# A change to a kernel

A Trainium2 kernel in raw Bass. Each change is traced through the code before it is run; then its result is given, and at the end why.

## The inputs

From the reference program:

~~~python
kernel_name = 'mk_adj_resnorm_d4_adj_r2_cb04d1'
~~~

The reference program's inputs, by name, type and shape:

~~~text
x: float32 [5000, 128]
adj: float32 [5000, 5000]
L0_gnn_h0: float32 [5000, 128]
L0_gnn_y: float32 [5000, 16]
L1_gnn_W1: float32 [64, 128]
L1_gnn_W2: float32 [64, 64]
L1_gnn_W3: float32 [64, 128]
L1_gnn_U1: float32 [2, 128, 128]
L1_gnn_U2: float32 [2, 128, 128]
L1_gnn_ln_g: float32 [128]
L1_gnn_ln_b: float32 [128]
L2_gnn_W: float32 [128, 128]
L2_gnn_a_l: float32 [4, 32]
L2_gnn_a_r: float32 [4, 32]
L2_gnn_bias: float32 [128]
L3_gnn_W: float32 [128, 128]
L3_gnn_a: float32 [256, 1]
L3_gnn_w_ih: float32 [384, 128]
L3_gnn_w_hh: float32 [384, 128]
L3_gnn_b_ih: float32 [384]
L3_gnn_b_hh: float32 [384]
~~~

## The kernel

This version passes the check below. Parts that the changes do not touch are left out, as marked.

~~~python
from contextlib import ExitStack
import concourse.bass as bass
from concourse import mybir
F32 = mybir.dt.float32
BF16 = mybir.dt.bfloat16
I32 = mybir.dt.int32
ALU = mybir.AluOpType
ACT = mybir.ActivationFunctionType
AX = mybir.AxisListType
N = 5000
F = 128
P = 125
NB = N // P
FA = F + 1
GC = 4
GW = GC * P
NG = NB // GC
PIECES = 5
PC = NB // PIECES
CLASSES = 16
ATT = 64
# ... lines 22 to 30 left out
VW = NB * FA
VA, VB, VC, VD = 0, VW, 2 * VW, 3 * VW
XT = 4 * VW
KT = XT + N
EB = KT + N
RING = EB + 2 * N
SCR = RING + N
ARENA = SCR + N // 2
V2W = NB * H * DA
O2 = V2W
ERB = 2 * V2W
HB = ERB + H * N
HALF = N // 2
# ... lines 44 to 56 stand in the diff
    with ExitStack() as ctx:
        arena = ctx.enter_context(nc.sbuf_tensor("arena", [128, ARENA], F32))
        ident = ctx.enter_context(nc.sbuf_tensor("ident", [128, 128], F32))
        wt = ctx.enter_context(nc.sbuf_tensor("wt", [128, 2300], F32))
        turned = ctx.enter_context(nc.sbuf_tensor("turned", [P, 2, GW], F32))
        cols = ctx.enter_context(nc.sbuf_tensor("cols", [128, 416], F32))
        icols = ctx.enter_context(nc.sbuf_tensor("icols", [128, 8], I32))
        pair = ctx.enter_context(nc.sbuf_tensor("pair", [128, 2 * NB * H], F32))
        chosen = ctx.enter_context(nc.sbuf_tensor("chosen", [128, DEPTH, ATT + 2], F32))
        row_ids = ctx.enter_context(nc.sbuf_tensor("row_ids", [128, 4], I32))
        ps = ctx.enter_context(nc.psum_tensor("ps", [128, 8, 512], F32))
# ... lines 68 to 73 left out
        def spread(row):
# ... lines 75 to 94 left out
        ONES, TOTALS = wt[0:P, 1664:1664 + P], wt[0:P, 1800:1800 + F]
        reached, lifted = pair[0:P, 0:NB * H], pair[0:P, NB * H:2 * NB * H]
        s_filled = ctx.enter_context(nc.semaphore("bank_filled"))
        s_emptied = ctx.enter_context(nc.semaphore("bank_emptied"))
# ... lines 99 to 102 left out
        with nc.semaphore("s_zero") as s_zero, nc.semaphore("s_x") as s_x, nc.semaphore("s_id") as s_id, \
                nc.Block() as block:
            @block.gpsimd
            def _(g):
                g.memset(ident[:, :], 0.0).then_inc(s_zero, 1)
                g.wait_ge(s_zero, 1)
                g.affine_select(out=ident[:, :], in_=ident[:, :], compare_op=ALU.not_equal, fill=1.0,
# ... lines 110 to 112 left out
            def _(sp):
                sp.dma_start(nodes(VA, FA)[:, :, 0:F], nat(x)).then_inc(s_x, 16)
# ... lines 115 to 128 left out
            def _(v):
                v.memset(nodes(VA, FA)[:, :, F:FA], 1.0)
                v.memset(cols[:, :], 0.0)
                v.drain()
        with ExitStack() as c0:
            sem = lambda n: c0.enter_context(nc.semaphore("l0_" + n))
            SLOTS, QUAD = 5, 4
            PER = NB // QUAD
            QUADS = NG * PER
            QW = QUAD * GW
            loaded = [sem(f"loaded{q}") for q in range(SLOTS)]
            s_gram, s_weights, s_abs, s_added = sem("gram"), sem("weights"), sem("abs"), sem("added")
            s_agg, s_norm, s_agg_kept, s_norm_kept = sem("agg"), sem("norm"), sem("agg_kept"), sem("norm_kept")
            ring = rows(EB, SLOTS * QW, 128)
            quad = lambda q: ring[0:P, (q % SLOTS) * QW:(q % SLOTS + 1) * QW]
            mags = lambda q: rows(VD + (q % 2) * QW, QW)
            mag_sum = lambda s: rows(VB + (s % 2) * QW, QW)
# ... lines 146 to 148 left out
            block = c0.enter_context(nc.Block())
            @block.sync
            def _(sp):
                for q in range(QUADS):
# ... lines 153 to 156 left out
                    sp.dma_start(ring[:, (q % SLOTS) * QW:(q % SLOTS + 1) * QW],
                                 adj_wide[s * 128:(s + 1) * 128, i * QW:(i + 1) * QW])\
                      .then_inc(loaded[q % SLOTS], 16)
            @block.tensor
            def _(pe):
# ... lines 162 to 169 left out
                def aggregate(q):
# ... lines 171 to 174 left out
                    for k in range(QUAD):
                        c = i * QUAD + k
                        mm = pe.matmul(agg(s), nodes(VA, FA)[:, c, 0:F], quad(q)[:, k * GW:(k + 1) * GW],
                                       start=(c == 0), stop=(c == NB - 1))
                    mm.then_inc(s_agg, 1)
                def sum_weights(s):
# ... lines 181 to 183 left out
                    for c in range(GC):
                        for k in range(QUAD):
                            at = k * GW + c * P
                            mm = pe.matmul(norm(s)[:, c:c + 1], mag_sum(s)[:, at:at + P],
                                           nodes(VA, FA)[:, 0, F:FA], start=(k == 0), stop=(k == QUAD - 1))
                    mm.then_inc(s_norm, 1)
# ... lines 190 to 198 left out
            def _(v):
                def weights(q):
                    v.wait_ge(loaded[q % SLOTS], 16 * (q // SLOTS + 1))
# ... lines 202 to 222 left out
            def _(a):
                def keep(s):
                    a.wait_ge(s_agg, (s + 1) * PER)
                    a.activation(rows(KT + s * GW, GW, F), agg(s), ACT.Copy).then_inc(s_agg_kept, 1)
                    a.wait_ge(s_norm, s + 1)
                    a.activation(stat[:, s * GC:(s + 1) * GC], norm(s), ACT.Copy).then_inc(s_norm_kept, 1)
# ... lines 229 to 236 left out
        with nc.semaphore("l0_back") as s_back, nc.semaphore("l0_copied") as s_copied, nc.Block() as block:
            @block.tensor
            def _(pe):
                for g in range(NG):
                    if g >= 2:
                        pe.wait_ge(s_copied, g - 1)
                    for c in range(GC):
                        o = (g * GC + c) * P
                        mm = pe.transpose(ps[0:P, g % 2, c * F:(c + 1) * F], rows(KT + o, P, F), ident[:, :])
                    mm.then_inc(s_back, 1)
            @block.scalar
            def _(a):
                for g in range(NG):
                    a.wait_ge(s_back, g + 1)
                    a.activation(nodes(VB, FA)[:, g * GC:(g + 1) * GC, 0:F],
                                 ps[0:P, g % 2, :].rearrange("p (c f) -> p c f", c=GC), ACT.Copy)\
                     .then_inc(s_copied, 1)
        def finish_layer(name, prepare, scratch_at, target):
            with nc.semaphore(name + "_var") as s_var, nc.semaphore(name + "_std") as s_std, \
                    nc.semaphore(name + "_done") as s_done, nc.semaphore(name + "_out") as s_out, \
# ... lines 257 to 273 left out
        def residual0(v):
            norm = stat[:, 0:NB]
            agg, x0, h = (nodes(at, FA)[:, :, 0:F] for at in (VB, VA, VC))
# ... lines 277 to 289 left out
        finish_layer("l0", residual0, VD, VA)
        def transposed(src, width, dst):
            past = banks["used"]
            banks["used"] += NG
            with nc.Block() as block:
                @block.tensor
                def _(pe):
                    for g in range(NG):
                        if g >= 2:
                            pe.wait_ge(s_emptied, past + g - 1)
                        for c in range(GC):
                            mm = pe.transpose(ps[0:F, g % 2, c * P:(c + 1) * P],
                                              nodes(src, width)[:, g * GC + c, 0:F], ident[0:P, 0:P])
                        mm.then_inc(s_filled, 1)
                @block.scalar
                def _(a):
                    for g in range(NG):
                        a.wait_ge(s_filled, past + g + 1)
                        a.activation(rows(dst + g * GW, GW, F), ps[0:F, g % 2, 0:GW], ACT.Copy)\
                         .then_inc(s_emptied, 1)
        def keys_at(g):
            half = ATT * (g % 2)
            return arena[half:half + ATT, KT + g // 2 * GW:KT + (g // 2 + 1) * GW]
# ... lines 313 to 315 left out
        def keys_and_queries(name):
            with nc.semaphore(name + "_p") as s_p, nc.semaphore(name + "_v") as s_v, \
                    nc.semaphore(name + "_q") as s_q, nc.Block() as block:
# ... lines 319 to 332 left out
                def _(a):
                    for g in range(NG):
                        a.wait_ge(s_p, g + 1)
                        a.activation(keys_at(g), ps[0:ATT, 0, 0:GW], ACT.Copy)\
                         .then_inc(s_v, 1)
                        a.activation(half_q, ps[0:ATT, 1, 0:GW], ACT.Copy).then_inc(s_v, 1)
                        a.wait_ge(s_q, g + 1)
                        a.activation(queries_at(g), ps[0:ATT, 2, 0:GW], ACT.Copy).then_inc(s_v, 1)
        own_queries = arena[0:P, EB:EB + NB * (ATT + 2)].rearrange("p (b f) -> p b f", b=NB)
        places = rows(SCR, NB).bitcast(I32)
        def keys_and_arranged_queries(name):
            with ExitStack() as c3:
                sem = lambda n: c3.enter_context(nc.semaphore(f"{name}_{n}"))
                s_first, s_key, s_half, s_second = sem("first"), sem("key"), sem("half"), sem("second")
                s_own, s_step, s_sum, s_ids, s_zero = sem("own"), sem("step"), sem("sum"), sem("ids"), sem("zero")
# ... lines 348 to 353 left out
                block = c3.enter_context(nc.Block())
# ... lines 355 to 364 left out
                def _(pe):
                    for g in range(NG):
# ... lines 367 to 378 left out
                        for c in range(GC):
                            mm = pe.matmul(ps[0:P, 3 + g % 2, c * ATT:(c + 1) * ATT], half_q[:, c * P:(c + 1) * P],
                                           wt[0:ATT, 128:192], start=True, stop=True)
                        mm.then_inc(s_second, 1)
# ... lines 383 to 389 left out
                def _(a):
                    for g in range(NG):
                        a.wait_ge(s_first, 2 * g + 1)
                        a.activation(keys_at(g), ps[0:ATT, g % 2, 0:GW], ACT.Copy).then_inc(s_key, 1)
# ... lines 394 to 396 left out
                        a.activation(half_q, ps[0:ATT, 2, 0:GW], ACT.Copy).then_inc(s_half, 1)
                        a.wait_ge(s_second, g + 1)
                        a.activation(own_queries[:, g * GC:(g + 1) * GC, 0:ATT],
                                     ps[0:P, 3 + g % 2, 0:GC * ATT].rearrange("p (c f) -> p c f", c=GC), ACT.Copy)\
                         .then_inc(s_own, 1)
                @block.vector
                def _(v):
# ... lines 404 to 437 left out
                    v.tensor_tensor(behind, behind, spot, ALU.subtract)
                    v.drain()
                    v.tensor_tensor(behind, behind, light, ALU.mult)
                    v.drain()
                    v.tensor_tensor(spot, spot, behind, ALU.add)
# ... lines 443 to 449 stand in the diff
                s_max, s_exp, s_kept = sem("max"), sem("exp"), sem("kept")
                s_cand, s_link = sem("cand"), sem("link")
                s_turn, s_taken, s_used, s_out = sem("turn"), sem("taken"), sem("used"), sem("out")
                if arranged:
# ... lines 454 to 464 stand in the diff
                ring = rows(RING, N)
                work = [rows(EB, N), rows(EB + N, N), rows(XT, N)]
                query = [[wt[half:half + ATT, at:at + P] for half in (0, ATT)] for at in (960, 1085, 1210)]
                CANDS = 8 * N // span
                cands = [wt[0:P, 1336:1336 + CANDS], pair[0:P, 0:CANDS], cols[0:P, 80:80 + CANDS]]
                neg_max = [cols[0:P, 400 + k:401 + k] for k in range(DEPTH)]
                total = [cols[0:P, 404 + k:405 + k] for k in range(DEPTH)]
                windows = wt[0:P, 1656:1656 + CANDS]
                flags = wt[0:P, 1976:1980]
                zeros = wt[0:P, 1980:1980 + WINDOW]
                merged, mergedT = wt[0:32, 2024:2056], wt[0:32, 2056:2088]
                vals = wt[0:P, 2100:2100 + WINDOW]
                sums = wt[0:P, 2124:2125 + WINDOW]
                limits = wt[0:P, 2150:2150 + WINDOW]
                counts = wt[0:P, 2174:2174 + WINDOW]
                needles = wt[0:P, 2198:2198 + WINDOW]
# ... lines 481 to 485 left out
                bank_logit = [ps[0:P, k, 0:GW] for k in (2, 3, 6, 7)]
                freed = [NG - 2, NG - 1, NG - 4, NG - 3] + [g - 4 for g in range(4, NG)]
                acc_attend = ps[0:P, 4, 0:FA]
                acc_spread = ps[0:P, 5, 0:FA]
                query_turned = ps[0:ATT, 4, 2 * P:3 * P]
                spread_from, spread_to = (VA, VC), (VC, VA)
                block = c1.enter_context(nc.Block())
                @block.sync
                def _(sp):
                    def adjacency(n):
                        r = n % NB
                        for q in range(PIECES):
                            if n:
                                sp.wait_ge(s_spread, (n - 1) * PIECES + q + 1)
                            sp.dma_start(ring[:, q * 1000:(q + 1) * 1000],
                                         adj_tiles[r * P:(r + 1) * P, q * 1000:(q + 1) * 1000])\
                              .then_inc(loaded[q], 16)
                    def chosen_rows(b):
                        if b == 0:
                            sp.wait_ge(s_placed, 16 * NB)
                        if b >= DEPTH:
                            sp.wait_ge(s_query_turned, b - DEPTH + 1)
                            sp.wait_ge(s_ids, b - DEPTH + 1)
# ... lines 509 to 521 stand in the diff
                            chosen_rows(b + DEPTH)
                        if spreads:
                            for n in in_block(b):
                                adjacency(n)
                if arranged:
                    @block.gpsimd
                    def _(gp):
# ... lines 529 to 531 left out
                        def read_ids(b):
                            k = b % DEPTH
                            gp.wait_ge(chosen_in[k], 16 * (b // DEPTH + 1))
                            if b >= DEPTH:
                                gp.wait_ge(s_scattered, 16 * (b - DEPTH + 1))
                            gp.tensor_copy(row_ids[0:P, k:k + 1], chosen[0:P, k, ATT:ATT + 1]).then_inc(s_ids, 1)
                        def scatter(b):
                            k = b % DEPTH
                            gp.wait_ge(s_ids, b + 1)
                            gp.wait_ge(s_out, b + 2)
                            gp.indirect_dma_start(out=att_saved, out_offset=bass.IndirectOffsetOnAxis(ap=row_ids[0:P, k:k + 1], axis=0),
                                                  in_=nodes(raw_attend, FA)[:, b, :], in_offset=None).then_inc(s_scattered, 16)
                        read_ids(0)
                        read_ids(1)
                        for b in range(NB):
                            if b + 2 < NB:
                                read_ids(b + 2)
                            scatter(b)
# ... lines 550 to 561 stand in the diff
                            j = (g * GC + c) * P
                            mm = pe.transpose(banks_turn[:, g % 2, c * P:(c + 1) * P],
                                              work[b % DEPTH][:, j:j + P], ident[0:P, 0:P])
                        mm.then_inc(s_turn, 1)
                    def multiply(b, g):
                        pe.wait_ge(s_taken, b * NG + g + 3)
                        for c in range(GC):
                            j = g * GC + c
# ... lines 570 to 576 stand in the diff
                        for g in range(NG):
# ... lines 578 to 599 stand in the diff
                            pe.wait_ge(s_out, b - 2)
                        if b >= 1:
                            pe.wait_ge(s_query, 2 * b)
# ... lines 603 to 609 stand in the diff
                            turn_query(b)
                        logits(b)
                    if spreads:
                        for n in range(ahead_of_logits, first_in[0]):
                            diffuse(n)
# ... lines 615 to 623 stand in the diff
                                diffuse(n)
                    attend(NB - 1)
                @block.scalar
                def _(a):
                    a.sem_inc(s_copied, NG)
                    a.sem_inc(s_taken, 2)
                    a.sem_inc(s_out, 1)
                    def set_query(b):
                        if arranged:
                            a.wait_ge(s_query_turned, b + 1)
                            source = query_turned
                        else:
# ... lines 636 to 659 stand in the diff
                    def keep_diffused(n):
                        a.wait_ge(s_diffused, n + 1)
                        r = n % NB
# ... lines 663 to 669 stand in the diff
                        copy_logits(b)
                    exponentials(0)
                    if spreads:
                        for n in range(ahead_of_logits, first_in[0]):
                            keep_diffused(n)
# ... lines 675 to 690 stand in the diff
                        small[:, 0:1], small[:, 1:2], small[:, 2:4], small[:, 4:5], small[:, 5:6],
                        small[:, 6:7], small[:, 7:8])
                    lo, hi = small[:, 2:3], small[:, 3:4]
                    halves, mid, mass = small[:, 8:10], small[:, 10:11], small[:, 11:12]
                    is_low, is_high = icols[0:P, 0:1], icols[0:P, 1:2]
# ... lines 696 to 699 left out
                    ordinal = small[:, 24:24 + WINDOW]
                    is_open = flags[0:P, 0:1].bitcast(I32)
                    verdicts, dropped_count, dropped = small[:, 48:54], small[:, 54:55], windows[:, 0:8 * rounds]
# ... lines 703 to 705 left out
                    v.memset(zeros, 0.0)
                    v.memset(vals, 0.0)
                    v.memset(verdicts, 0.0)
                    for k in range(WINDOW):
                        v.memset(ordinal[:, k:k + 1], float(k + 1))
# ... lines 711 to 717 stand in the diff
                        ahead["next"] += 1
                    def highest(par):
                        v.tensor_reduce(neg_max[par], cands[par], AX.X, ALU.max, negate=True)\
                         .then_inc(s_max, 1)
                    def link(instruction):
                        if ahead["next"] < CHUNKS:
                            instruction.then_inc(s_link, 1)
                            ahead["links"] += 1
                    def settle():
                        if ahead["next"] < CHUNKS:
                            one_maximum()
# ... lines 729 to 734 stand in the diff
                        settle()
                    def gather_flags():
                        for n, at in enumerate((32, 64, 96)):
                            height = min(32, P - at)
                            link(v.tensor_copy(flags[0:height, n + 1:n + 2], flags[at:at + height, 0:1]))
# ... lines 740 to 745 left out
                        while ahead["next"] < CHUNKS:
# ... lines 747 to 765 left out
                    def search(par):
                        w, cand = work[par], cands[par]
                        link(v.tensor_scalar(goal, total[par], TOP_P, None, ALU.mult))
                        link(v.tensor_scalar(cut, total[par], (1 - TOP_P) * (1 - 1e-3) / N * steps[0], None,
# ... lines 770 to 773 left out
                        for k, f in enumerate(steps):
                            mass_above(cand, windows, cut, mass)
                            if k + 1 < len(steps):
                                f2 = steps[k + 1]
# ... lines 778 to 782 left out
                        f = steps[-1]
# ... lines 784 to 798 left out
                        for r in range(1, rounds):
# ... lines 800 to 803 left out
                        least_kept(goal, 8 * rounds)
                        link(v.tensor_scalar(verdicts[:, 4:5], vals[:, 8 * rounds - 1:8 * rounds], found, 2.0,
                                             ALU.is_ge, ALU.mult))
                        link(v.scalar_tensor_tensor(out=dropped, in0=sums[:, 0:8 * rounds], scalar=goal,
                                                    in1=vals[:, 0:8 * rounds], op0=ALU.is_ge, op1=ALU.mult))
                        settle()
                        link(v.scalar_tensor_tensor(out=counts[:, 0:8 * rounds], in0=dropped, scalar=found,
                                                    in1=zeros[:, 0:8 * rounds], op0=ALU.is_ge, op1=ALU.max,
# ... lines 812 to 814 left out
                    def judge():
# ... lines 816 to 820 left out
                        if rounds > 1:
# ... lines 822 to 829 left out
                    def bisect(values, out_, aim):
# ... lines 831 to 836 left out
                        split_at_mid(values, out_, aim)
                    def split_at_mid(values, out_, aim):
                        mass_above(values, out_, mid, mass)
# ... lines 840 to 846 left out
                    def candidates_up_to_hi(w, cand):
                        for half in range(2):
# ... lines 849 to 852 left out
                            for c in range(HALF // span):
                                at = 8 * (half * HALF // span + c)
                                v.max(cand[:, at:at + 8], scratch[:, c * span:(c + 1) * span])
# ... lines 856 to 936 left out
                    def keep(par):
                        w = work[par]
# ... lines 939 to 941 left out
                        if rounds > 1:
# ... lines 943 to 945 left out
                        with v.If(ties > 0):
                            at = 8 if rounds > 1 else 0
                            v.match_replace(w, needles[:, at:at + 8], w, 0.0)
                            v.drain()
                            with v.If(ties > 1):
                                drop_ties(w)
                    def step(b, u, tag, then, more_blocks=True, hinted=True):
                        w, cand = work[u], cands[u]
                        plain, opened = f"{name}_{tag}_plain", f"{name}_{tag}_open"
# ... lines 955 to 961 stand in the diff
                        v.wait_ge(s_exp, b + 1)
# ... lines 963 to 970 stand in the diff
                        with on_vector(opened):
                            mass_above(cand, windows, hi, base)
                            with v.Fori(0, REFINE_ROUNDS[0]):
                                second = worst()
                                with v.If(second > 2):
# ... lines 976 to 980 left out
                        then.enter_context(on_vector(plain))
                        keep(u)
                        v.drain().then_inc(s_kept, 1)
                    def scale_spread():
                        raw, degree = nodes(VC, FA), stat[:, 0:NB]
                        v.wait_ge(s_diff_kept, NB)
# ... lines 987 to 993 left out
                    ROUND = 4 * DEPTH
                    straight = ROUND if spreads else 0
                    ROUNDS = (NB - 1 - straight) // ROUND
                    ahead.update(par=0, next=0)
                    v.wait_ge(s_copied, 2 * NG)
                    for _ in range(CHUNKS):
                        one_maximum()
                    v.drain()
                    highest(0)
                    v.drain()
                    with ExitStack() as then:
                        for b in range(straight):
                            if b == scaled_at:
                                scale_spread()
                            step(b, b % DEPTH, f"block{b}", then, hinted=b > 8)
                        v.br(name + "_rounds")
                    nc.switch_bb(name + "_rounds")
                    with v.Fori(0, ROUNDS) as k:
                        with ExitStack() as then:
                            for u in range(ROUND):
                                step(k * ROUND + (u + straight), u % DEPTH, f"round{u}", then)
                            v.br(name + "_round_end")
                        nc.switch_bb(name + "_round_end")
                    with ExitStack() as then:
                        for b in range(straight + ROUNDS * ROUND, NB):
                            step(b, b % DEPTH, f"block{b}", then, more_blocks=b + 1 < NB)
                        v.br(name + "_over")
                    nc.switch_bb(name + "_over")
        def mix_in(name, h_at, terms):
            with nc.semaphore(name + "_m") as s_m, nc.semaphore(name + "_a") as s_a, nc.Block() as block:
                @block.tensor
                def _(pe):
                    for g in range(NG):
                        if g >= 2:
                            pe.wait_ge(s_a, g - 1)
                        for c in range(GC):
                            o = (g * GC + c) * P
                            z = ps[0:P, g % 2, c * F:(c + 1) * F]
                            for n, (at, weights) in enumerate(terms):
                                mm = pe.matmul(z, rows(at + o, P, F), wt[0:F, weights:weights + F],
                                               start=(n == 0), stop=(n == len(terms) - 1))
                        mm.then_inc(s_m, 1)
# ... lines 1036 to 1047 left out
        def copy_stage(name, pairs):
            with nc.semaphore(name + "_c") as s_c, nc.Block() as block:
# ... lines 1050 to 1062 left out
                    t = nodes(at, FA)[:, :, 0:F]
                    v.tensor_tensor(t, t, per_row(r), ALU.mult)
                    v.memset(nodes(at, FA)[:, :, F:FA], 1.0)
                    v.drain()
            vector_stage(body)
# ... lines 1068 to 1078 stand in the diff
            transposed(VB, FA, XT)
            transposed(VA, FA, EB)
            transposed(VD, FA, EB + N)
            copy_stage("l1b", [(nodes(VB, FA)[:, :, 0:F], nat(x_saved)), (nodes(VC, FA)[:, :, 0:F], nat(x_saved))])
            mix_in("l1m", VB, [(KT, 192), (XT, 448), (EB, 192 + F), (EB + N, 448 + F)])
            with nc.semaphore("l1_var") as s_var, nc.semaphore("l1_std") as s_std, nc.Block() as block:
                @block.vector
                def _(v):
                    y = nodes(VB, FA)[:, :, 0:F]
                    layer_norm(v, y, nodes(VD, F), stat, s_var, s_std, 1)
                    v.tensor_tensor(y, y, spread(wt[0:P, 704:832]), ALU.mult)
                    v.drain()
                    v.tensor_tensor(y, y, spread(wt[0:P, 832:960]), ALU.add)
# ... lines 1092 to 1096 left out
            finish_layer("l1f", lambda v: (v.tensor_tensor(
                nodes(VA, FA)[:, :, 0:F], nodes(VB, FA)[:, :, 0:F], nodes(VC, FA)[:, :, 0:F], ALU.add),
                v.drain()), VD, VA)
        def shift_terms(name, heads, width, values):
            with nc.semaphore(name + "_v") as s_v, nc.semaphore(name + "_t") as s_t, \
                    nc.semaphore(name + "_e") as s_e, nc.Block() as block:
                n = NB * heads
                per_head = cols[0:P, 400:400 + heads]
                highest = cols[0:heads, 404:405]
# ... lines 1106 to 1110 left out
                def _(v):
# ... lines 1112 to 1114 left out
                    v.tensor_reduce(highest, ps[0:heads, 0, 0:P], AX.X, ALU.max)
                    v.drain()
                    v.tensor_scalar(diagonal, ident[0:heads, 0:heads], highest, None, ALU.mult)
# ... lines 1118 to 1127 left out
                    split = values.rearrange("p b (h d) -> p b h d", h=heads)
# ... lines 1129 to 1133 left out
                def _(pe):
                    pe.wait_ge(s_v, 1)
                    pe.transpose(ps[0:heads, 0, 0:P], per_head, ident[0:P, 0:P]).then_inc(s_t, 1)
# ... lines 1137 to 1144 left out
        def source_rows(name, heads, weights, hT, dst):
            with nc.semaphore(name + "_m") as s_m, nc.semaphore(name + "_e") as s_e, nc.Block() as block:
# ... lines 1147 to 1164 left out
        def attend_l2():
            with ExitStack() as c2:
                sem = lambda n: c2.enter_context(nc.semaphore(f"l2_{n}"))
                SLOTS, WSLOTS, PASS = 3, 6, 2 * GW
                PAIRS = NB // 2
                loaded = [sem(f"loaded{q}") for q in range(SLOTS)]
                s_looped, s_open, s_weight = sem("looped"), sem("open"), sem("weight")
                s_used, s_kept, s_back, s_out = sem("used"), sem("kept"), sem("back"), sem("out")
# ... lines 1173 to 1180 left out
                loops_before = lambda n: sum(1 for m in range(n + 1) for c in (2 * (m % PAIRS), 2 * (m % PAIRS) + 1)
                                             if c // 8 == m // PAIRS)
                block = c2.enter_context(nc.Block())
                @block.sync
                def _(sp):
                    for n in range(5 * PAIRS):
# ... lines 1187 to 1189 left out
                        for g in range(2):
                            sp.dma_start(slot(n)[:, g, :, :].rearrange("p c w -> p (c w)"),
                                         adj_wide[(2 * r + g) * 128:(2 * r + g + 1) * 128,
                                                  2 * k * GW:(2 * k + 2) * GW]).then_inc(loaded[n % SLOTS], 16)
                @block.gpsimd
                def _(gp):
                    for n in range(5 * PAIRS):
                        r, k = divmod(n, PAIRS)
                        for c in (2 * k, 2 * k + 1):
# ... lines 1199 to 1202 left out
                            gp.wait_ge(loaded[n % SLOTS], 32 * (n // SLOTS + 1))
                            gp.tensor_tensor(own, own, ident[0:P, 0:P], ALU.add).then_inc(s_looped, 1)
                @block.scalar
                def _(a):
                    def open_entries(n):
                        a.wait_ge(loaded[n % SLOTS], 32 * (n // SLOTS + 1))
# ... lines 1209 to 1213 left out
                    def keep_pass(r):
                        for q in range(4):
# ... lines 1216 to 1218 left out
                            a.activation(sums[:, q * GW:(q + 1) * GW], ps[:, q, 0:GW], ACT.Copy).then_inc(s_kept, 1)
                    def keep_nodes(r):
                        for q in range(4):
# ... lines 1222 to 1224 left out
                            a.activation(out_view[:, b:b + GC, 2 * pr:2 * pr + 2, :],
                                         ps[0:P, 4 + q, :].rearrange("p (c t f) -> p c t f", c=GC, t=2)[:, :, :, 0:DA],
                                         ACT.Copy).then_inc(s_out, 1)
# ... lines 1228 to 1251 left out
                def _(pe):
                    def weigh(r, c, pr):
                        m = (r * NB + c) * H + 2 * pr
                        pe.wait_ge(s_weight, m + 2)
                        for g in range(2):
# ... lines 1257 to 1259 left out
                            for t in range(2):
                                at = (c * H + 2 * pr + t) * DA
                                mm = pe.matmul(ps[64 * t:64 * t + 64, q, 0:GW], flat_v[:, at:at + 64],
                                               weight(m + t)[:, g * GW:(g + 1) * GW],
                                               start=(c == 0), stop=(c == NB - 1))
                        mm.then_inc(s_used, 1)
                    def turn_back(r):
                        for q in range(4):
# ... lines 1268 to 1270 left out
                            for c in range(GC):
                                mm = pe.transpose(ps[0:P, 4 + q, c * 128:(c + 1) * 128],
                                                  sums[:, q * GW + c * P:q * GW + (c + 1) * P], ident[:, :])
                            mm.then_inc(s_back, 1)
# ... lines 1275 to 1281 left out
        def attend_l3(v_at, src_at, out_at):
            with ExitStack() as c2:
                sem = lambda n: c2.enter_context(nc.semaphore(f"l3_{n}"))
                SLOTS, WSLOTS = 6, 8
                PAIRS = NB // 2
                loaded = [sem(f"loaded{q}") for q in range(SLOTS)]
                s_open, s_weight, s_used, s_kept = sem("open"), sem("weight"), sem("used"), sem("kept")
# ... lines 1289 to 1292 left out
                block = c2.enter_context(nc.Block())
                @block.sync
                def _(sp):
                    for n in range(NG * PAIRS):
# ... lines 1297 to 1299 left out
                        sp.dma_start(slot(n), adj_wide[g * 128:(g + 1) * 128, 2 * k * GW:(2 * k + 2) * GW])\
                          .then_inc(loaded[n % SLOTS], 16)
                @block.scalar
                def _(a):
                    def keep(g):
                        a.wait_ge(s_used, (g + 1) * NB)
                        a.activation(nodes(out_at, FA)[:, g * GC:(g + 1) * GC, :], acc(g), ACT.Copy).then_inc(s_kept, 1)
                    for n in range(NG * PAIRS):
                        g, k = divmod(n, PAIRS)
                        a.wait_ge(loaded[n % SLOTS], 16 * (n // SLOTS + 1))
# ... lines 1310 to 1328 left out
                def _(pe):
                    for m in range(NG * NB):
# ... lines 1331 to 1334 left out
                        for k in range(GC):
                            mm = pe.matmul(acc(g)[:, k, :], weight(m)[:, k * P:(k + 1) * P],
                                           nodes(v_at, FA)[:, c, :], start=(c == 0), stop=(c == NB - 1))
                        mm.then_inc(s_used, 1)
        def sum_of_values(name, v_at, dst):
            with nc.semaphore(name + "_z") as s_z, nc.semaphore(name + "_m") as s_m, nc.Block() as block:
# ... lines 1341 to 1344 left out
                def _(pe):
                    pe.wait_ge(s_z, 1)
                    for b in range(NB):
                        mm = pe.matmul(ps[0:P, 0, 0:F], ONES, nodes(v_at, FA)[:, b, 0:F],
                                       start=(b == 0), stop=(b == NB - 1))
                    mm.then_inc(s_m, 1)
                @block.scalar
                def _(a):
                    a.wait_ge(s_m, 1)
                    a.activation(dst, ps[0:P, 0, 0:F], ACT.Copy)
        def divide_by_degree(at, totals, scratch_at):
            def body(v):
# ... lines 1357 to 1363 left out
                v.tensor_tensor(extra, spread(totals), per_row(lone), ALU.mult)
# ... lines 1365 to 1371 left out
        def linear_stage(jobs):
            past = banks["used"]
            banks["used"] += len(jobs)
            with nc.Block() as block:
                @block.tensor
                def _(pe):
                    for n, (products, _) in enumerate(jobs):
                        if n >= 4:
                            pe.wait_ge(s_emptied, past + n - 3)
                        for bank_part, lhsT, rhs, start, stop in products:
                            mm = pe.matmul(bank_part(ps[:, n % 4, :]), lhsT, rhs, start=start, stop=stop)
                        mm.then_inc(s_filled, 1)
                @block.scalar
                def _(a):
                    for n, (_, copies) in enumerate(jobs):
                        a.wait_ge(s_filled, past + n + 1)
                        for dst, bank_part in copies:
                            cp = a.activation(dst, bank_part(ps[:, n % 4, :]), ACT.Copy)
# ... lines 1390 to 1395 left out
        if STOP >= 2:
            XS, XST, HT = VB, EB, EB + N
            W2, AR, B2, AL = wt[0:F, 0:128], wt[0:P, 128:256], wt[0:P, 256:384], 384
            al_col = wt[0:F, 900:901]
            with nc.semaphore("l2_w") as s_w, nc.semaphore("l2_s") as s_s, nc.semaphore("l2_d") as s_d, \
# ... lines 1401 to 1409 left out
                xv = nodes(VA, FA)[:, :, 0:F]
# ... lines 1411 to 1472 left out
            with nc.semaphore("l2_v") as s_v, nc.semaphore("l2_a") as s_a, nc.Block() as block:
# ... lines 1474 to 1476 left out
                def _(v):
# ... lines 1478 to 1488 left out
                    v.tensor_tensor(y, y, spread(B2), ALU.add)
# ... lines 1490 to 1509 left out
                    v.tensor_tensor(nodes(VA, FA)[:, :, 0:F], y, nodes(X2, F), ALU.add)
# ... lines 1511 to 1520 left out
        if STOP >= 3:
# ... lines 1522 to 1524 left out
            with nc.semaphore("l3_w") as s_w, nc.Block() as block:
# ... lines 1526 to 1573 left out
            with nc.semaphore("l3_v") as s_v, nc.semaphore("l3_a") as s_a, nc.Block() as block:
# ... lines 1575 to 1640 left out
~~~

## The check

Each version is built for the chip and then run in the instruction-level simulator with its race detector on. The run must end, and the outputs must be finite and agree with the reference within bounds. A version can fail by a data race, a semaphore race, a deadlock, NaN or inf, wrong values, a read of memory that it has not written, or a refusal by the build. The simulator fills memory that was never written with NaN and refuses most reads of bytes that still belong to an earlier tile.

## Change 1, to the kernel above

~~~diff
--- before.py
+++ after.py
@@ -44,13 +44,16 @@
 STEPS = [2.0 ** (8.0 / 2 ** k) for k in range(8)]
 WINDOW = 24
 DEPTH = 3
+HALFWAY = 5
 SLACK = 1e-6
 TINY = 1e-37
 BISECTIONS = 3
 CANDIDATE_BISECTIONS = 4
 REFINE_ROUNDS = (4, 3)
 LIGHT = 0.55
-SPREADS = (5, 3, [4] * 8 + [0, 3, 3] + [1, 1, 2, 1] * 6 + [2, 2, 0, 0, 0])
+SPREAD_FIRST = 20
+SPREAD_PIECES = [2, 3] * 20
+SPREADS = (5, 3, [4, 4, 4, 0] + [4] * 4 + [1, 1, 1, 0] * 8)
 def gnn_kernel(nc, x, adj_tiles, adj_wide, h0, yT, w1T, w2T, w3T, u1T, u2T, ln_g, ln_b,
                g2_wT, a_l, a_r, bias2, g3_w, g3_a, w_ihT, w_hhT, b_ih, b_hh, x_saved, q_saved, att_saved, out):
     nat = lambda d: d.rearrange("(b p) f -> p b f", p=P)
@@ -443,7 +446,10 @@
                     v.drain()
                     v.tensor_copy(places, spot)
                     v.drain()
-        def attention_step(name, v_attend, raw_attend, steps, rounds, span, spreads=(), arranged=False):
+        loaded = [ctx.enter_context(nc.semaphore(f"adjacency_loaded{q}")) for q in range(PIECES)]
+        s_spread, s_diffused, s_diff_kept = (ctx.enter_context(nc.semaphore("adjacency_" + n))
+                                             for n in ("spread", "diffused", "diff_kept"))
+        def attention_step(name, v_attend, raw_attend, steps, rounds, span, spreads=(), pieces=(), arranged=False):
             with ExitStack() as c1:
                 sem = lambda n: c1.enter_context(nc.semaphore(f"{name}_{n}"))
                 s_query, s_logit, s_copied = sem("query"), sem("logit"), sem("copied")
@@ -454,11 +460,13 @@
                     s_query_turned, s_ids = sem("query_turned"), sem("ids")
                     s_placed, s_scattered = sem("placed"), sem("scattered")
                     chosen_in = [sem(f"chosen_in{k}") for k in range(DEPTH)]
+                if pieces:
+                    pieces_in = lambda b: range(sum(pieces[:b]), sum(pieces[:b + 1]))
+                    ended_in = lambda b: [n // PIECES for n in pieces_in(b) if n % PIECES == PIECES - 1]
                 if spreads:
-                    loaded = [sem(f"loaded{q}") for q in range(PIECES)]
-                    s_spread, s_diffused, s_diff_kept = sem("spread"), sem("diffused"), sem("diff_kept")
                     s_scaled = sem("scaled")
                     ahead_of_logits, ahead_of_blocks, per_block = spreads
+                    ahead_of_logits += SPREAD_FIRST
                     first_in = [ahead_of_logits + ahead_of_blocks + sum(per_block[:b]) for b in range(NB + 1)]
                     in_block = lambda b: range(first_in[b], first_in[b + 1])
                     scaled_at = next(b for b in range(NB) if first_in[b] >= NB) + 1
@@ -509,13 +517,16 @@
                         sp.dma_start(chosen[0:P, b % DEPTH, 0:ATT + 1], q_saved[b * P:(b + 1) * P, :])\
                           .then_inc(chosen_in[b % DEPTH], 16)
                     if spreads:
-                        for n in range(ahead_of_logits):
+                        for n in range(SPREAD_FIRST, ahead_of_logits):
                             adjacency(n)
                     if arranged:
                         for b in range(DEPTH):
                             chosen_rows(b)
                     if spreads:
                         for n in range(ahead_of_logits, first_in[0]):
+                            adjacency(n)
+                    if pieces:
+                        for n in range(SPREAD_FIRST):
                             adjacency(n)
                     for b in range(NB):
                         if arranged and b + DEPTH < NB:
@@ -550,12 +561,15 @@
                         gp.wait_ge(s_scattered, 16 * NB)
                 @block.tensor
                 def _(pe):
+                    def logit(b, g):
+                        if g == 0:
+                            pe.wait_ge(s_query, 2 * b + 2)
+                        pe.wait_ge(s_copied, (b if g >= 4 else b - 1) * NG + freed[g] + 1 + NG)
+                        pe.matmul(bank_logit[g % 4], query[b % DEPTH][g % 2], keys_at(g),
+                                  start=True, stop=True).then_inc(s_logit, 1)
                     def logits(b):
-                        pe.wait_ge(s_query, 2 * b + 2)
                         for g in range(NG):
-                            pe.wait_ge(s_copied, (b if g >= 4 else b - 1) * NG + freed[g] + 1 + NG)
-                            pe.matmul(bank_logit[g % 4], query[b % DEPTH][g % 2], keys_at(g),
-                                      start=True, stop=True).then_inc(s_logit, 1)
+                            logit(b, g)
                     def turn(b, g):
                         pe.wait_ge(s_taken, b * NG + g + 1)
                         for c in range(GC):
@@ -570,7 +584,7 @@
                             mm = pe.matmul(acc_attend, turned[:, g % 2, c * P:(c + 1) * P],
                                            nodes(v_attend, FA)[:, j, :], start=(j == 0), stop=(j == NB - 1))
                         mm.then_inc(s_used, 1)
-                    def attend(b):
+                    def attend(b, beside=None, halfway=()):
                         pe.wait_ge(s_kept, b + 1)
                         pe.wait_ge(s_out, b + 1)
                         turn(b, 0)
@@ -578,22 +592,30 @@
                             if g + 1 < NG:
                                 turn(b, g + 1)
                             multiply(b, g)
-                    def diffuse(n):
+                            if beside is not None:
+                                logit(beside, g)
+                            if g == HALFWAY:
+                                for n in halfway:
+                                    diffuse_piece(n // PIECES, n % PIECES)
+                    def diffuse_piece(n, q):
                         r = n % NB
                         values = nodes(spread_from[n // NB], FA)
-                        if n == NB:
+                        if n == NB and q == 0:
                             pe.wait_ge(s_scaled, 1)
-                        if n:
+                        if n and q == 0:
                             pe.wait_ge(s_diff_kept, n)
+                        pe.wait_ge(loaded[q], 16 * n + 16)
+                        for c in range(PC):
+                            j = q * PC + c
+                            mm = pe.matmul(acc_spread, ring[:, j * P:(j + 1) * P], values[:, j, :],
+                                           start=(j == 0), stop=False)
+                        mm.then_inc(s_spread, 1)
+                        if q == PIECES - 1:
+                            pe.matmul(acc_spread, ident[0:P, 0:P], values[:, r, :],
+                                      start=False, stop=True).then_inc(s_diffused, 1)
+                    def diffuse(n):
                         for q in range(PIECES):
-                            pe.wait_ge(loaded[q], 16 * n + 16)
-                            for c in range(PC):
-                                j = q * PC + c
-                                mm = pe.matmul(acc_spread, ring[:, j * P:(j + 1) * P], values[:, j, :],
-                                               start=(j == 0), stop=False)
-                            mm.then_inc(s_spread, 1)
-                        pe.matmul(acc_spread, ident[0:P, 0:P], values[:, r, :],
-                                  start=False, stop=True).then_inc(s_diffused, 1)
+                            diffuse_piece(n, q)
                     def turn_query(b):
                         pe.wait_ge(chosen_in[b % DEPTH], 16 * (b // DEPTH) + 16)
                         if b >= 3:
@@ -603,7 +625,7 @@
                         pe.transpose(query_turned, chosen[0:P, b % DEPTH, 0:ATT], ident[0:P, 0:P])\
                           .then_inc(s_query_turned, 1)
                     if spreads:
-                        for n in range(ahead_of_logits):
+                        for n in range(SPREAD_FIRST, ahead_of_logits):
                             diffuse(n)
                     for b in range(2):
                         if arranged:
@@ -615,9 +637,13 @@
                     for b in range(NB):
                         if arranged and b + 2 < NB:
                             turn_query(b + 2)
+                        woven = not arranged and 0 < b < NB - 2
                         if b > 0:
-                            attend(b - 1)
-                        if b + 2 < NB:
+                            attend(b - 1, b + 2 if woven else None, pieces_in(b) if pieces else ())
+                        elif pieces:
+                            for n in pieces_in(b):
+                                diffuse_piece(n // PIECES, n % PIECES)
+                        if b + 2 < NB and not woven:
                             logits(b + 2)
                         if spreads:
                             for n in in_block(b):
@@ -636,24 +662,32 @@
                             source = queries_at(b // GC)[:, b % GC * P:(b % GC + 1) * P]
                         for half in range(2):
                             a.activation(query[b % DEPTH][half], source, ACT.Copy).then_inc(s_query, 1)
+                    def copy_logit(b, g):
+                        a.wait_ge(s_logit, b * NG + g + 1)
+                        a.activation(work[b % DEPTH][:, g * GW:(g + 1) * GW], bank_logit[g % 4],
+                                     ACT.Copy).then_inc(s_copied, 1)
                     def copy_logits(b):
                         for g in range(NG):
-                            a.wait_ge(s_logit, b * NG + g + 1)
-                            a.activation(work[b % DEPTH][:, g * GW:(g + 1) * GW], bank_logit[g % 4],
-                                         ACT.Copy).then_inc(s_copied, 1)
+                            copy_logit(b, g)
                     def exponentials(b):
                         par = b % DEPTH
                         a.wait_ge(s_max, b + 1)
                         a.activation(cands[par], cands[par], ACT.Exp, bias=neg_max[par]).then_inc(s_cand, 1)
                         a.activation(work[par], work[par], ACT.Exp, bias=neg_max[par],
                                      accum_out=total[par]).then_inc(s_exp, 1)
-                    def take(b):
+                    def take(b, beside=None):
                         for g in range(NG):
                             a.wait_ge(s_turn, b * NG + g + 1)
                             if g >= 2:
                                 a.wait_ge(s_used, b * NG + g - 1)
                             a.activation(turned[:, g % 2, :], banks_turn[:, g % 2, :], ACT.Copy)\
                              .then_inc(s_taken, 1)
+                            if beside is not None and g > 0:
+                                copy_logit(beside, g - 1)
+                            if beside is not None and g == HALFWAY:
+                                exponentials(beside - 1)
+                        if beside is not None:
+                            copy_logit(beside, NG - 1)
                         a.wait_ge(s_used, (b + 1) * NG)
                         a.activation(nodes(raw_attend, FA)[:, b:b + 1, :], acc_attend.unsqueeze(1),
                                      ACT.Copy).then_inc(s_out, 1)
@@ -663,7 +697,7 @@
                         a.activation(nodes(spread_to[n // NB], FA)[:, r:r + 1, :], acc_spread.unsqueeze(1),
                                      ACT.Copy).then_inc(s_diff_kept, 1)
                     if spreads:
-                        for n in range(ahead_of_logits):
+                        for n in range(SPREAD_FIRST, ahead_of_logits):
                             keep_diffused(n)
                     for b in range(2):
                         set_query(b)
@@ -675,16 +709,23 @@
                     for b in range(NB):
                         if b + 2 < NB:
                             set_query(b + 2)
+                        woven = not arranged and 0 < b < NB - 2
                         if b > 0:
-                            take(b - 1)
-                        if b + 2 < NB:
+                            take(b - 1, b + 2 if woven else None)
+                        if pieces and b > 0:
+                            for n in ended_in(b - 1):
+                                keep_diffused(n)
+                        if b + 2 < NB and not woven:
                             copy_logits(b + 2)
-                        if b + 1 < NB:
+                        if b + 1 < NB and not woven:
                             exponentials(b + 1)
                         if spreads:
                             for n in in_block(b):
                                 keep_diffused(n)
                     take(NB - 1)
+                    if pieces:
+                        for n in ended_in(NB - 1):
+                            keep_diffused(n)
                 @block.vector
                 def _(v):
                     goal, cut, lo_hi, found, reach, base, gain = (
@@ -711,7 +752,7 @@
                     v.memset(minus_one.bitcast(I32), -1)
                     v.drain()
                     CHUNKS = N // span
-                    ahead = {"par": 0, "next": CHUNKS, "links": 0}
+                    ahead = {"par": 0, "next": CHUNKS, "links": 0, "owed": False}
                     def one_maximum():
                         par, c = ahead["par"], ahead["next"]
                         v.max(cands[par][:, 8 * c:8 * c + 8], work[par][:, c * span:(c + 1) * span])
@@ -729,6 +770,9 @@
                             v.wait_ge(s_link, ahead["links"])
                         else:
                             v.drain()
+                            if ahead["owed"]:
+                                highest(ahead["par"])
+                                ahead["owed"] = False
                     def mass_above(values, out_, limit, result):
                         link(v.scalar_tensor_tensor(out=out_, in0=values, scalar=limit, in1=values,
                                                     op0=ALU.is_gt, op1=ALU.mult, accum_out=result))
@@ -955,7 +999,8 @@
                         on_vector = lambda label: nc.body(label, valid_engines=bass.OrderedEngineSet([v.engine]))
                         early = v.mark_branch_hint_location() if hinted else None
                         v.sem_clear(s_link)
-                        ahead.update(par=(u + 1) % DEPTH, next=0 if more_blocks else CHUNKS, links=0)
+                        ahead.update(par=(u + 1) % DEPTH, next=0 if more_blocks else CHUNKS, links=0,
+                                     owed=more_blocks)
                         if more_blocks:
                             v.wait_ge(s_copied, (b + 2) * NG + NG)
                         v.wait_ge(s_cand, b + 1)
@@ -963,8 +1008,9 @@
                         link(v.memset(gain, 0.0))
                         settle()
                         search(u)
-                        if more_blocks:
+                        if ahead["owed"]:
                             highest((u + 1) % DEPTH)
+                            ahead["owed"] = False
                         jump = v.br_lt(worst(), 3, on_true=plain, on_false=opened)
                         if hinted:
                             jump.branch_hint(early)
@@ -1068,11 +1114,11 @@
         if STOP >= 1:
             transposed(VA, FA, XT)
             keys_and_queries("l1q0")
-            attention_step("s0", VA, VB, STEPS[0:6], 1, 2 * P)
+            attention_step("s0", VA, VB, STEPS[0:6], 1, 2 * P, pieces=SPREAD_PIECES)
             normalise(VB)
             transposed(VB, FA, XT)
             keys_and_arranged_queries("l1q1")
-            attention_step("s1", VB, VD, STEPS[0:7], WINDOW // 8, P, SPREADS, True)
+            attention_step("s1", VB, VD, STEPS[0:7], WINDOW // 8, P, SPREADS, arranged=True)
             copy_stage("l1o", [(nodes(VD, FA), att_saved.rearrange("(b p) f -> p b f", p=P))])
             normalise(VD, VA)
             transposed(VC, FA, KT)
~~~

### Trace

1. Hunks in order.
   - Constants: `HALFWAY = 5`, `SPREAD_FIRST = 20`, `SPREAD_PIECES = [2, 3] * 20`, new `SPREADS`.
   - `loaded`, `s_spread`, `s_diffused`, `s_diff_kept` move from the step scope to `ctx`.
   - `pieces_in` and `ended_in` are new; `ahead_of_logits += SPREAD_FIRST`.
   - Sync queue: the second step starts at n = 20, the first loads n = 0..19 into `ring`.
   - TensorE: `logit(b, g)` is split out. `attend` gains `beside` (banks 2, 3, 6, 7) and `halfway` (bank 5). `diffuse` becomes `diffuse_piece`.
   - ScalarE: `copy_logit`; `take` gains `beside`; `keep_diffused` follows `ended_in(b - 1)`.
   - VectorE: `ahead["owed"]` lets `settle` issue `highest` early.
   - Calls: "s0" gets `pieces=SPREAD_PIECES`, "s1" keeps `SPREADS`.

2. Do the counts agree? `SPREAD_PIECES` sums to 100 = 20 * `PIECES`. In "s1", `ahead_of_logits` is 25 and `first_in[0]` is 28. `per_block` has 4 + 4 + 32 = 40 entries and sums to 12 + 16 + 24 = 52, giving 80 = 2 * NB. `first_in[3]` is 40, so `scaled_at` is 4. TensorE first meets n = 40 in block 4, and `scale_spread` runs before vector step 4. It needs `s_diff_kept` 40, which ScalarE reaches at the end of its block 2. The counts close.

3. Do the persistent semaphores carry across the steps? After twenty rows, `s_spread` would be 100, `s_diff_kept` 20 and each `loaded[q]` 320. Row 20 waits for `s_spread` at 96 + q, for `loaded[q]` 336 and for `s_diff_kept` 20. These agree if "s0" finishes.

4. Is a `work` slot overwritten while it is being read? In block 1, `take(0, 3)` copies logits of block 3 into `work[0]`, which `turn(0, g)` reads. `copy_logit(3, g - 1)` follows `a.wait_ge(s_turn, g + 1)`, so the turn of group g - 1 has finished. The last group is copied after the s_turn wait for g = 9. The wait on `s_turn` closes it.

5. Can the woven logits and copies block each other? `logit(3, 4)` waits for `s_copied` at 30 + 0 + 1 + 10 = 41, the copy of block 3's group 0. ScalarE makes it in `take` at g = 1, after the turn of group 1, which TensorE issued in its g = 0 trip. `logit(3, 5)` needs 42, made at g = 2 after turn 2 and `s_used` 1, both already issued. That closes. Banks 2, 3, 6, 7 are reused only after those copies.

6. Can `exponentials(2)` inside `take(0, 3)` at g = 5 block? It needs `s_max` 3. Vector step 1 issues `highest(2)` after `s_copied` 40, which `copy_logits(2)` gave in block 0, and after `s_cand` 2 and `s_exp` 2, from `exponentials(1)` in block 0. TensorE is not needed for these. The same holds in block 2: `exponentials(3)` needs `s_max` 4 from step 2, whose `s_copied` 50 comes from the copies in `take(0, 3)`, and whose `s_exp` 3 comes from `exponentials(2)`. That closes.

7. Does early `highest` read unfinished candidates? In `settle`, the `else` branch runs when `next` has reached `CHUNKS`, and `v.drain()` comes before `highest(ahead["par"])`. `owed` is then cleared, so the explicit call after `search(u)` is not a second one. One `s_max` increment per step remains.

8. Rows of the spread in "s0", by hand. `pieces_in(0)` = {0, 1}, `pieces_in(1)` = {2, 3, 4}, `pieces_in(2)` = {5, 6}.
   - TensorE block 0: pieces 0 and 1 of row 0, `start=True` at j = 0. Nothing is awaited but `loaded`, since n = 0.
   - TensorE block 1: `attend(0, 3, {2, 3, 4})`. After g = 5 it runs q = 2, 3, 4 of row 0, and the identity product raises `s_diffused` to 1.
   - The interleaved open group in bank 5 shares no bank with the turns, attend or logit products as printed (`banks_turn` is defined in left-out lines), so its partial sum is not cleared by bank 4's `start`.

9. Who empties bank 5, and when? In ScalarE block 1, `take(0, 3)` is followed by `for n in ended_in(b - 1)`, that is `ended_in(0)`. Pieces 0 and 1 hold none with n % 5 == 4, so nothing is kept. In block 2 the order is `set_query(4)`, `take(1, 4)`, then `ended_in(1)` = [0] and `keep_diffused(0)`. The first increment of `s_diff_kept` therefore stands behind all of `take(1, 4)`.

10. Does TensorE need that increment inside `attend(1)`? Block 2 is `attend(1, 4, {5, 6})`. At g == 5, after `turn(1, 6)`, `multiply(1, 5)` and `logit(4, 5)`, it calls `diffuse_piece(1, 0)`. There `if n and q == 0: pe.wait_ge(s_diff_kept, n)` waits for 1. At that point the turns of groups 0..6 of block 1 are issued, so `s_turn` reaches 10 + 7 = 17 and no more.

11. Can `take(1, 4)` finish with `s_turn` at 17? At g = 6 it waits for 17 and for `s_used` 15, both available (`multiply(1, 5)` brings `s_used` to 16), and `copy_logit(4, 5)` has its logit. At g = 7 it waits for `s_turn` 18. `turn(1, 7)` is the first call in TensorE's g = 6 trip, after the wait of step 10. ScalarE's `activation` for row 0 comes after `take`. Each engine thus waits for the other.

12. Could another source raise `s_diff_kept`? Its only printed increment is in `keep_diffused`. ScalarE's opening `sem_inc` lines cover `s_copied`, `s_taken` and `s_out`, and the two early `keep_diffused` loops are under `if spreads`, which is empty in "s0". The ScalarE block loop stands complete in the diff. `s_diff_kept` is new in `ctx` and "s0" is its first user. The cycle has no exit, and no schedule avoids it, because each engine's waits are met in program order.

13. Remaining places. `ring` reuse by the sync queue waits for `s_spread` per piece, so row 1's first piece is loaded after piece 0's matmuls. VC is written by `keep_diffused` in "s0". Whether `queries_at`, `half_q` or `normalise` use VC stands in left-out lines, and none of that is reached before block 2.

14. Weighing. The woven logits, the candidate maximum and the counts all close. The wait for `s_diff_kept` 1 halfway through `attend(1)` against the wait for `s_turn` 18 in `take(1, 4)` is certain and comes in block 2 of the first attention step. The forecast is a hang, with ScalarE and TensorE waiting on each other and VectorE and the sync queue behind them.

Verdict before the run: it deadlocks (chance of passing: 3 in 100).

### Result

The version deadlocked.

~~~text
DeadlockException: Deadlock detected!
simulate(): machine quiescent with 5 timeline(s) still parked — deadlock:
  Core 0: PE waits for ACT, ACT waits for PE.
  The program has branches, so an instruction said to be still to come may never run.
  Core 0: PE is stuck at I-3588 (EventSemaphore, just before kernel.py:610): adjacency_diff_kept (Sem131) is 0 and must be >= 1. ACT I-9322 (Activation, kernel.py:697) would add 1, but comes 11 instructions after I-9303, where ACT is stuck; 79 more instructions would add to it.
  Core 0: ACT is stuck at I-9303 (EventSemaphore, just before kernel.py:683): s0_turn (Sem143) is 17 and must be >= 18. PE I-3610 (Matmult, kernel.py:577) would add 1, but comes 20 instructions after I-3588, where PE is stuck; 382 more instructions would add to it.
  Core 0: SP is stuck at I-3094 (DMACopy, kernel.py:508): adjacency_spread (Sem129) is 5 and must be >= 6. PE I-3596 (Matmult, kernel.py:610) would add 1, but comes 8 instructions after I-3588, where PE is stuck; 394 more instructions would add to it.
  Core 0: PL is stuck at I-17705 (EventSemaphore): barrier_Pool_Activation_PE_DVE_SP_gather (Sem96) is 0 and must be >= 4. ACT I-17696 (Drain, just after kernel.py:697) would add 1, but comes 1246 instructions after I-9303, where ACT is stuck; 155 more instructions would add to it.
  Core 0: DVE is stuck at I-12635 (EventSemaphore, just before kernel.py:1008): s0_copied (Sem137) is 56 and must be >= 60. ACT I-9306 (Activation, kernel.py:667) would add 1, but comes 2 instructions after I-9303, where ACT is stuck; 353 more instructions would add to it.
~~~

## Trying a fix

Steps 9 to 11 found it: PE waits for adjacency_diff_kept 1 inside attend(1), while ACT waits for s0_turn 18 inside take(1, 4), ahead of keep_diffused(0). The repair must keep a row finished in block b - 1 before take(b - 1); the row's final product was issued during attend(b - 2).

~~~diff
--- before.py
+++ after.py
@@ -711,9 +711,9 @@
                             set_query(b + 2)
                         woven = not arranged and 0 < b < NB - 2
-                        if b > 0:
-                            take(b - 1, b + 2 if woven else None)
                         if pieces and b > 0:
                             for n in ended_in(b - 1):
                                 keep_diffused(n)
+                        if b > 0:
+                            take(b - 1, b + 2 if woven else None)
                         if b + 2 < NB and not woven:
                             copy_logits(b + 2)
~~~

Rows end in odd blocks and start in even ones. With keep_diffused(n) ahead of take(b - 1), s_diffused already has its producer in attend(b - 2), and s_diff_kept rises before the next row's first piece. Row 19 ends in block 39 and is kept after take(NB - 1), giving 20 for the second step. The remaining risk is left-out code that uses VC or RING between the two attention steps, now that both are filled during "s0". Chance of passing: 84 in 100.

The patched version passed the check.

The run confirms that the moved lines end the deadlock and that the later counts close in the simulator; the patched version was not run on a chip. The patch cures the fault. It gives up no overlap that the change set out to gain, since the awaited row was finished in an earlier TensorE block. By the code, the keep could also stand inside `take(b - 1)`, before its trip at g = 7 (not run), so the try's "must keep a row finished in block b - 1 before take(b - 1)" is stricter than needed.

## Why change 1 failed

The deciding rule, from the code and the message, is that each engine meets its waits in program order: an increment written behind a wait cannot help the partner to reach what that wait needs.

Before the change, "s0" had no diffusion. In "s1", `diffuse(n)` followed the whole `attend` in TensorE's block, and `keep_diffused(n)` followed the whole `take` in ScalarE's, so no row's wait fell inside the turn handshake.

A chip would hang as well: the Trainium skill's page "Debugging Trainium Hangs" lists unsatisfiable semaphore waits as a cause (not run).

The trace in hindsight. The forecast before the first run was right, and steps 9 to 11 decided it. Step 13 is false in "none of that is reached before block 2": ScalarE's printed `set_query(b)` for b = 0 and 1 reads `queries_at` before the block loop. The first write to VC by `keep_diffused` is indeed never reached in the failing version, and neither is `normalise(VB)`, which follows the step. Step 13 rested on left-out lines for where `queries_at` lies, and step 8 for `banks_turn`. The patched version does write VC in "s0" and passed, which settles that doubt for the simulator only. The woven logits ran as far as `s0_copied` 56, in line with steps 5 and 6.

To carry over. When work for one accumulator is woven into the middle of another engine's handshake loop, find the wait for its evacuation at the first reuse. In the evacuating engine's program order, the evacuation must stand before any wait that needs something the other engine issues only after that reuse wait.
